# A change to a kernel

A Trainium2 kernel in raw Bass. Each change is traced through the code before it is run; then its result is given, and at the end why.

## The inputs

The reference program's inputs, by name, type and shape:

~~~text
L0_attn_a_x: float32 [4, 1024, 128]
L0_attn_a_W_DQ: float32 [128, 32]
L0_attn_a_W_UQ: float32 [32, 128]
L0_attn_a_W_QR: float32 [32, 64]
L0_attn_a_W_DKV: float32 [128, 32]
L0_attn_a_W_UK: float32 [32, 128]
L0_attn_a_W_UV: float32 [32, 128]
L0_attn_a_W_KR: float32 [128, 4]
L0_attn_a_W_O: float32 [128, 128]
L0_attn_b_Wc_down: float32 [128, 64]
L0_attn_b_Wq_up: float32 [64, 128]
L0_attn_b_Wkv_up: float32 [64, 16]
L0_attn_b_Wc_proj: float32 [128, 128]
L0_ffn_w_gate: int32 [384, 128]
L0_ffn_w_up: int32 [384, 128]
L0_ffn_w_down: int32 [128, 384]
L1_attn_a_Wl: float32 [32, 128]
L1_attn_a_bl: float32 [32]
L1_attn_a_Wb: float32 [32, 128]
L1_attn_a_Wc: float32 [128, 32]
L1_attn_a_Dp: float32 [128]
L1_attn_b_Wq: float32 [128, 128]
L1_attn_b_bq: float32 [128]
L1_attn_b_Wk: float32 [128, 128]
L1_attn_b_bk: float32 [128]
L1_attn_b_Wv: float32 [128, 128]
L1_attn_b_bv: float32 [128]
L1_attn_b_Wa: float32 [1, 128]
L1_attn_b_ba: float32 [1]
L1_attn_b_Wb: float32 [1, 128]
L1_attn_b_bb: float32 [1]
L1_attn_b_Wg: float32 [128, 128]
L1_attn_b_bg: float32 [128]
L1_attn_b_Wo: float32 [128, 128]
L1_attn_b_bo: float32 [128]
L1_ffn_scale: float32 [128]
L1_ffn_gate_w: float32 [16, 128]
L1_ffn_gate_b: float32 [16]
L1_ffn_mlp1_w: float32 [16, 256, 128]
L1_ffn_mlp1_b: float32 [16, 256]
L1_ffn_mlp2_w: float32 [16, 128, 128]
L1_ffn_mlp2_b: float32 [16, 128]
~~~

## The kernel

This version passes the check below. Parts that the changes do not touch are left out, as marked.

~~~python
from contextlib import ExitStack
import numpy as np
import concourse.bass as bass
from concourse import mybir
F32 = mybir.dt.float32
BF16 = mybir.dt.bfloat16
I32 = mybir.dt.int32
ALU = mybir.AluOpType
ACT = mybir.ActivationFunctionType
AX_X = mybir.AxisListType.X
P = 128
B, S, D = 4, 1024, 128
TOK = B * S
NT = TOK // P
TB = S // P
GW = 512
NG = TOK // GW
GT = GW // P
H, DH, DR = 16, 8, 4
HG = H // 4
LAT_A, LAT_B = 32, 64
HID = 384
HC = HID // P
NS = 32
E, TOPK = 16, 4
# ... lines 26 to 29 left out
PARTS = 3
# ... lines 31 to 33 left out
class Stage:
# ... lines 35 to 43 left out
    def sb(self, name, shape, dt=F32):
        return self.ctx.enter_context(self.nc.sbuf_tensor(f"{self.name}_{name}", shape, dt))
    def ps(self, name, shape, dt=F32):
        return self.ctx.enter_context(self.nc.psum_tensor(f"{self.name}_{name}", shape, dt))
    def sem(self, name):
        self.sems.append(self.nc.alloc_semaphore(f"{self.name}_{name}"))
        return self.sems[-1]
# ... lines 51 to 70 left out
def norm_stage(nc, name, X, XnT, C, gain=None):
    rms = gain is not None
    with Stage(nc, name) as st:
# ... lines 74 to 87 left out
        s_sum = st.sem("sum")
# ... lines 89 to 181 left out
def gated_mlp(nc, name, X, XnT, C, w_gate, w_up, w_down):
    scale = float(np.float32(1.0 / 127.0))
    with Stage(nc, name) as st:
# ... lines 185 to 203 left out
        weights = ((wgT, gate), (wuT, up), (wdT, down))
# ... lines 205 to 247 left out
        def _(dve):
# ... lines 249 to 251 left out
            for k, (wT, bank) in enumerate(weights):
                dve.wait_ge(s_turn, k + 1)
                src = bank[:, 0, 0:HC, :] if k == 2 else bank[:, 0, 0:HC * P].rearrange("p (c n) -> p c n", c=HC)
# ... lines 255 to 268 left out
SEGMENTS = [[(0, 0, 1024)], [(1, 0, 896), (7, 896, 128)], [(2, 0, 768), (6, 768, 256)],
            [(3, 0, 640), (5, 640, 384)], [(4, 0, 512)]]
NSEG = len(SEGMENTS)
ITS = B * HG
def width(k):
    return sum(w for _, _, w in SEGMENTS[k])
# ... lines 275 to 286 left out
def project_a(nc, name, XnT, C, W, scratch, V):
    with Stage(nc, name) as st:
# ... lines 289 to 296 left out
        NR = H * DR + DR
# ... lines 298 to 319 left out
        s_turned = st.sem("turned")
# ... lines 321 to 326 left out
        rows = (P, P, NR)
        block = st.block()
        @block.sync
        def _(sp):
# ... lines 331 to 336 left out
            with sp.Fori(0, NG // 2) as r:
                for u in range(2):
                    g = r * 2 + u
                    cols = slice(u * GW, (u + 1) * GW)
# ... lines 341 to 411 left out
        def _(act):
# ... lines 413 to 417 left out
            def step(r, u, final=False):
                g = r * 2 + u
                act.wait_ge(s_out[u], 16 * NOUT * (r + 1))
                for w, ready in ((0, s_q), (1, s_k), (2, s_turned)):
                    n = rows[w]
                    src = turned[:, :] if w == 2 else p_qk[:, w, :]
# ... lines 424 to 438 left out
        def _(dve):
# ... lines 440 to 442 left out
            with dve.Fori(0, NG // 2) as r:
                for u in range(2):
                    g = r * 2 + u
                    cols = slice(u * GW, (u + 1) * GW)
# ... lines 447 to 450 left out
                    for w in range(3):
                        n = rows[w]
                        src = turned[:, :] if w == 2 else p_qk[:, w, :]
# ... lines 454 to 459 left out
def attend(nc, name, rows, V, OT, C, scale, load, nload):
    with Stage(nc, name) as st:
        Q = st.sb("Q", [rows, 2, 4, S], BF16)
        K = st.sb("K", [rows, 2, 4, S], BF16)
        Pr = st.sb("Pr", [P, 3, 4, S])
        PR_SLOT = (0, 1, 2, 0, 1, 2, 0, 1, 2, 1)
        ago = [next(a for a in range(1, 2 * NSEG) if PR_SLOT[n - a] == PR_SLOT[n]) for n in range(2 * NSEG)]
        Vs = st.sb("Vs", [P, 2, TB, 4, 32])
        scores = st.ps("scores", [P, 3, S])
        summed = st.ps("summed", [P, S])
        SLOT = (0, 1, 2, 1)
        s_load = [st.sem("load0"), st.sem("load1")]
        s_set = st.sem("set")
        s_vs = st.sem("vs")
        s_scores = st.sem("scores")
        s_exp = st.sem("exp")
        s_clip = st.sem("clip")
        s_mask = st.sem("mask")
        s_sum = st.sem("sum")
        s_ot = st.sem("ot")
        SC0 = 2 * 4 * NSEG
        EX0 = 4
        SU0 = 2 * NSEG
        OT0 = 1
        LAST = ITS // 2 - 1
        block = st.block()
        @block.sync
        def _(sp):
            with sp.Fori(0, ITS // 2) as r:
                for u in range(2):
                    it = r * 2 + u
                    sp.wait_ge(s_scores, it * (4 * NSEG) + SC0 - 4 * NSEG)
                    load(sp, Q, K, it, u, s_load[u])
        @block.gpsimd
        def _(pool):
            pool.memset(Vs[:, :, :, :, :], 0.0).then_inc(s_set, 1)
            pool.wait_ge(s_set, 1)
            pool.memset(Vs[:, :, :, :, DH:DH + 1], 1.0).then_inc(s_set, 1)
            pool.wait_ge(s_set, 2)
            def values(it, u):
                pool.wait_ge(s_sum, it * NSEG + SU0 - NSEG)
                src = V[:, bass.ds(it, 1), :, :].squeeze(1).rearrange("p k (j d) -> p k j d", j=4)
                pool.tensor_copy(Vs[:, u, :, :, 0:DH], src).then_inc(s_vs, 1)
            def iteration(r, u, final=False):
                it = r * 2 + u
                for k in range(NSEG):
                    firsts = [c0 for _, c0, _ in SEGMENTS[k]]
                    n = len(firsts)
                    for j in range(4):
                        pool.wait_ge(s_clip, (it * NSEG + k) * 4 + j + 1)
                        w = Pr[:, PR_SLOT[NSEG * u + k], j, :]
                        if n == 2:
                            w = w.rearrange("p (a n) -> p a n", n=P)[:, 0:firsts[1] // P + 1:firsts[1] // P, :]
                        else:
                            w = w[:, 0:P].rearrange("p (a n) -> p a n", n=P)
                        pool.tensor_tensor(w, w, seen[n], ALU.mult).then_inc(s_mask, 1)
                    if k == 1 and not final:
                        values(it + 1, 1 - u)
# ... lines 518 to 525 left out
        def _(pe):
            def make_scores(it, u, k, j):
                n = it * (4 * NSEG) + (4 * k + j)
                pe.wait_ge(s_exp, n + (3 if j % 2 else 1))
                out = scores[:, SLOT[j], :]
                for kb, c0, w in SEGMENTS[k]:
                    keys = K[:, u, j, kb * P:(kb + 1) * P]
                    at = c0
                    while at < c0 + w:
                        end = min(c0 + w, (at // GW + 1) * GW)
                        q0 = kb * P + at - c0
                        mm = pe.matmul(out[:, at:end], keys, Q[:, u, j, q0:q0 + end - at], start=True, stop=True)
                        at = end
                mm.then_inc(s_scores, 1)
            def pieces(k):
                return [(kb, c0, a, b) for kb, c0, _ in SEGMENTS[k]
                        for a, b in ((kb * P, GW), (max(kb * P, GW), S)) if a < b]
            def sum_values(u, k, some):
                for kb, c0, q0, q1 in some:
                    for j in range(4):
                        mm = pe.matmul(summed[32 * j:32 * j + 32, q0:q1], Vs[:, u, kb, j, :],
                                       Pr[:, PR_SLOT[NSEG * u + k], j, c0 + q0 - kb * P:c0 + q1 - kb * P],
                                       start=(kb == 0), stop=(kb == (3 if q1 == GW else 4)),
                                       skip_group_check=True)
                return mm
            def loads(r, u):
                pe.wait_ge(s_load[u], nload * 16 * (r + 1))
            def group(it, u, k):
                return (it, u, k) if k < NSEG else (it + 1, 1 - u, k - NSEG)
            def iteration(r, u, final=False):
                it = r * 2 + u
                pe.wait_ge(s_vs, it + 1)
                for k in range(NSEG):
                    ahead = None if final and k + 2 >= NSEG else group(it, u, k + 2)
                    if ahead:
                        make_scores(*ahead, 1)
                        make_scores(*ahead, 2)
                    pe.wait_ge(s_mask, (it * NSEG + k) * 4 + 4)
                    if k == 0:
                        pe.wait_ge(s_ot, it + 1)
                    some = pieces(k)
                    cut = (len(some) + 1) // 2 if ago[(NSEG * u + k + 2) % (2 * NSEG)] > 2 else len(some)
                    mm = sum_values(u, k, some[:cut])
                    if cut == len(some):
                        mm.then_inc(s_sum, 1)
                    if ahead:
                        make_scores(*ahead, 3)
                    if k + 3 == NSEG and not final:
                        loads(r + u, 1 - u)
                    if not (final and k + 3 >= NSEG):
                        make_scores(*group(it, u, k + 3), 0)
                    if some[cut:]:
                        sum_values(u, k, some[cut:]).then_inc(s_sum, 1)
            pe.sem_inc(s_scores, SC0)
            pe.sem_inc(s_sum, SU0)
# ... lines 581 to 591 left out
        def _(act):
            act.sem_inc(s_exp, EX0)
            with act.Fori(0, ITS // 2) as r:
                for u in range(2):
                    it = r * 2 + u
                    for k in range(NSEG):
                        act.wait_ge(s_sum, it * NSEG + (k + 1 - ago[NSEG * u + k] + SU0))
                        for j in range(4):
                            n = it * (4 * NSEG) + (4 * k + j)
                            act.wait_ge(s_scores, n + 1 + SC0)
                            w = width(k)
                            act.activation(Pr[:, PR_SLOT[NSEG * u + k], j, 0:w], scores[:, SLOT[j], 0:w], ACT.Exp,
                                           scale=scale).then_inc(s_exp, 1)
        @block.vector
        def _(dve):
            lo, hi = float(np.exp(-CLIP * scale)), float(np.exp(CLIP * scale))
            def clip(it, u, k, heads):
                for j in heads:
                    dve.wait_ge(s_exp, it * (4 * NSEG) + (4 * k + j + 1 + EX0))
                    w = Pr[:, PR_SLOT[NSEG * u + k], j, 0:width(k)]
                    dve.tensor_scalar(w, w, lo, hi, ALU.max, ALU.min).then_inc(s_clip, 1)
            def read_sums(it):
                dve.wait_ge(s_sum, it * NSEG + (NSEG + SU0))
                dve.tensor_copy(OT[:, bass.ds(it, 1), :].squeeze(1), summed[:, :]).then_inc(s_ot, 1)
            def iteration(r, u):
                it = r * 2 + u
                for k in range(2, NSEG):
                    clip(it, u, k, range(4))
                clip(it + 1, 1 - u, 0, range(4))
                clip(it + 1, 1 - u, 1, (0, 1))
                read_sums(it)
                clip(it + 1, 1 - u, 1, (2, 3))
            dve.sem_inc(s_ot, OT0)
# ... lines 625 to 633 left out
def project_out(nc, name, X, OT, C, w_o, scratch):
    with Stage(nc, name) as st:
# ... lines 636 to 641 left out
        s_zero = st.sem("zero")
# ... lines 643 to 653 left out
        def _(sp):
            for j in range(4):
                row = 32 * j + DH
                sp.dma_start(scratch.sums[j:j + 1, :, :], OT[row:row + 1, :, :]).then_inc(s_even, 16)
# ... lines 658 to 660 left out
            src = w_o.rearrange("(g j d) n -> j d g n", g=HG, j=4)
            for j in range(4):
                sp.dma_start(wo[32 * j:32 * j + DH, :, :], src[j]).then_inc(s_w, 16)
# ... lines 664 to 666 left out
            for j in range(4):
                row = 32 * j + DH
                sp.dma_start(OT[row:row + 1, :, :], scratch.sums[j:j + 1, :, :]).then_inc(s_back, 16)
# ... lines 670 to 702 left out
        def _(dve):
# ... lines 704 to 707 left out
            def scale(r, u):
                g = r * 2 + u
                dve.wait_ge(s_y, g + 1)
                for hg in range(HG):
                    dve.wait_ge(s_fac, g * HG + (hg + 1))
                    o = OT[:, bass.ds(r * HG + hg, 1), u * GW:(u + 1) * GW].squeeze(1)
                    dve.tensor_tensor(heads[:, u, hg, :], factor[:, hg, :], o, ALU.mult).then_inc(s_heads, 1)
            def add(r, u):
                g = r * 2 + u
                dve.wait_ge(s_y, g + 3)
                xt = X[:, bass.ds(g * GT, GT), :]
# ... lines 719 to 728 left out
def attention_a(nc, name, X, XnT, C, W):
    scratch = Scratch(nc, name, True)
    with ExitStack() as ctx:
        V = ctx.enter_context(nc.sbuf_tensor(f"{name}_V", [P, ITS, TB, 4 * DH], F32))
        project_a(nc, f"{name}p", XnT, C, W, scratch, V)
        def load(sp, Q, K, it, u, sem):
            one = bass.ds(it, 1)
            for i in range(PARTS):
                qc = scratch.qc[one, i, :, :].squeeze(0).rearrange("(j d) t -> d j t", d=DH)
                qr = scratch.qr[one, i, :, :].squeeze(0).rearrange("(j d) t -> d j t", d=DR)
                kc = scratch.kc[one, :, :, :].squeeze(0).rearrange("i (j d) t -> i d j t", d=DH)
                kr = scratch.kr[one, :, :, :].squeeze(0)
                for m in range(PARTS):
                    a, b = (i * PARTS + m) * DH, QC + (i * PARTS + m) * DR
                    sp.dma_start(Q[a:a + DH, u, :, :], qc).then_inc(sem, 16)
                    sp.dma_start(Q[b:b + DR, u, :, :], qr).then_inc(sem, 16)
                    sp.dma_start(K[a:a + DH, u, :, :], kc[m]).then_inc(sem, 16)
                    sp.dma_start(K[b:b + DR, u, :, :],
                                 kr[m:m + 1].rearrange("i d t -> d i t").to_broadcast([DR, 4, S])).then_inc(sem, 16)
        OT = ctx.enter_context(nc.sbuf_tensor(f"{name}_OT", [P, ITS, S], F32))
        attend(nc, f"{name}s", QC + QR, V, OT, C, float((DH + DR) ** -0.5), load, 4 * PAIRS)
        project_out(nc, f"{name}o", X, OT, C, W['W_O'], scratch)
def project_b(nc, name, XnT, C, W, scratch, V):
    with Stage(nc, name) as st:
        wd = st.sb("wd", [P, LAT_B])
        wq = st.sb("wq", [LAT_B, P])
        wkv = st.sb("wkv", [LAT_B, 2 * DH])
# ... lines 756 to 758 left out
        p_lat = st.ps("p_lat", [LAT_B, GW])
        p_q = st.ps("p_q", [P, GW])
        p_k = st.ps("p_k", [DH, GW])
        p_v = st.ps("p_v", [P, GT, P])
# ... lines 763 to 775 left out
        rows = (P, DH)
# ... lines 777 to 779 left out
        def _(sp):
            for dst, src in ((wd, W['Wc_down']), (wq, W['Wq_up']), (wkv, W['Wkv_up'])):
                sp.dma_start(dst[:, :], src).then_inc(s_w, 16)
            sp.sem_inc(s_out[0], 16 * NOUT)
            sp.sem_inc(s_out[1], 16 * NOUT)
            with sp.Fori(0, NG // 2) as r:
                for u in range(2):
                    g = r * 2 + u
                    cols = slice(u * GW, (u + 1) * GW)
                    sp.wait_ge(s_p3, g * 2 + 4)
                    for hg in range(HG):
                        for w, dram, a, n in ((0, scratch.qc, 4 * DH * hg, 4 * DH), (1, scratch.kc, 0, DH)):
                            dst = dram[bass.ds(r * HG + hg, 1), :, :, cols].squeeze(0).rearrange("i e t -> e i t")
# ... lines 793 to 796 left out
        def _(pool):
            pool.sem_inc(s_p3, 2)
            with pool.Fori(0, NG // 2) as r:
                for u in range(2):
                    g = r * 2 + u
                    for w in range(2):
                        n = rows[w]
# ... lines 804 to 806 left out
        @block.tensor
        def _(pe):
            pe.wait_ge(s_w, 48)
            pe.sem_inc(s_v, 2)
            with pe.Fori(0, NG // 2) as r:
                for u in range(2):
                    g = r * 2 + u
                    pe.wait_ge(s_lats, g + 1)
                    pe.matmul(p_lat[:, :], wd[:, :], XnT[:, bass.ds(g * GW, GW)], start=True,
                              stop=True).then_inc(s_lat, 1)
                    pe.wait_ge(s_lats, g + 2)
                    pe.wait_ge(s_rest, g * 2 + 2)
                    pe.matmul(p_q[:, :], wq[:, :], lat[:, u, :], start=True, stop=True).then_inc(s_q, 1)
                    pe.matmul(p_k[:, :], wkv[:, 0:DH], lat[:, u, :], start=True, stop=True).then_inc(s_k, 1)
                    pe.wait_ge(s_vout, g + 1)
                    for i in range(GT):
                        mm = pe.matmul(p_v[:, i, 0:DH], lat[:, u, i * P:(i + 1) * P], wkv[:, DH:2 * DH],
                                       start=True, stop=True)
                    mm.then_inc(s_v, 1)
        @block.scalar
        def _(act):
            act.sem_inc(s_lats, 1)
            with act.Fori(0, NG // 2) as r:
                for u in range(2):
                    g = r * 2 + u
                    act.wait_ge(s_lat, g + 1)
                    act.wait_ge(s_v, g + 1)
                    act.copy(lat[:, u, :], p_lat[:, :]).then_inc(s_lats, 1)
                    act.wait_ge(s_out[u], 16 * NOUT * (r + 1))
                    for w, ready in ((0, s_q), (1, s_k)):
                        act.wait_ge(ready, g + 1)
                        act.copy(parts[0:rows[w], u, w, 0, :], banks[w][:, :]).then_inc(s_p1, 1)
                    for w in range(2):
                        n = rows[w]
                        act.wait_ge(s_rest, g * 2 + w + 3)
                        act.copy(parts[0:n, u, w, 1, :], rest[0:n, w, :]).then_inc(s_p2, 1)
        @block.vector
        def _(dve):
            dve.sem_inc(s_rest, 2)
            dve.sem_inc(s_vout, 1)
            with dve.Fori(0, NG // 2) as r:
                for u in range(2):
                    g = r * 2 + u
                    for w in range(2):
                        n = rows[w]
                        dve.wait_ge(s_p1, g * 2 + w + 1)
                        dve.wait_ge(s_p3, g * 2 + w + 1)
                        dve.tensor_tensor(rest[0:n, w, :], banks[w][:, :], parts[0:n, u, w, 0, :],
                                          ALU.subtract).then_inc(s_rest, 1)
                    dve.wait_ge(s_v, g + 3)
# ... lines 857 to 881 stand in the diff
        s_ones = st.sem("ones")
# ... lines 883 to 888 stand in the diff
        s_read = st.sem("read")
        s_top = st.sem("top")
# ... lines 891 to 899 stand in the diff
        @block.sync
        def _(sp):
            def load_rows(it, u):
                load(sp, Qm, Km, it, u, s_loadm[u])
            def send_and_load(it, u):
                load(sp, Q, K, it, u, s_load[u])
                sp.wait_ge(s_split, it * NSTEP + NSTEP)
                sp.dma_start(mx[:, bass.ds(it, 1), :, :].squeeze(1).rearrange("i j (k q) -> (j k) i q", q=P),
                             parts[:, :, :]).then_inc(s_mx, 16)
                sp.wait_ge(s_mx, it * 16 + 16)
                sp.dma_start(Q[QC:QC + PARTS, u, :, :], mx[:, bass.ds(it, 1), :, :].squeeze(1)).then_inc(s_load[u], 16)
            def iteration(r, u, rows_too=True):
                it = r * 2 + u
# ... lines 913 to 919 stand in the diff
            sp.wait_ge(s_rows, NUNIT)
            load_rows(2, 0)
            sp.wait_ge(s_ones, 1)
            send_and_load(0, 0)
            with sp.Fori(0, LAST - 1) as r:
                iteration(r, 0)
                iteration(r, 1)
            iteration(LAST - 1, 0)
            iteration(LAST - 1, 1, rows_too=False)
            iteration(LAST, 0, rows_too=False)
        @block.gpsimd
# ... lines 931 to 995 stand in the diff
                it = r * 2 + u
                units = iter(range(NUNIT if rows_too else 0))
# ... lines 998 to 1038 stand in the diff
            for it in range(2):
                pe.wait_ge(s_loadm[it], nload * 16)
                if it:
                    turn(0)
                    turned_is_read(0)
# ... lines 1044 to 1051 stand in the diff
            iteration(LAST, 0, rows_too=False)
# ... lines 1053 to 1099 stand in the diff
                    dve.tensor_copy(parts[:, i, :], src[:, :]).then_inc(s_split, 1)
                    if i < PARTS - 1:
                        dve.wait_ge(s_split, it * NSTEP + (2 * i + 2))
                        dve.tensor_tensor(rest[:, :], src[:, :], parts[:, i, :], ALU.subtract).then_inc(s_split, 1)
                        src = rest
            def iteration(r, u):
                it = r * 2 + u
# ... lines 1107 to 1113 stand in the diff
            with dve.Fori(0, LAST) as r:
                iteration(r, 0)
                iteration(r, 1)
            dve.wait_ge(s_mx, 16 * (ITS - 1))
            split(ITS - 1)
def attention_b(nc, name, X, XnT, C, W):
    scratch = Scratch(nc, name, False)
    with ExitStack() as ctx:
        V = ctx.enter_context(nc.sbuf_tensor(f"{name}_V", [P, ITS, TB, DH], F32))
        project_b(nc, f"{name}p", XnT, C, W, scratch, V)
        def load(sp, Q, K, it, u, sem):
            one = bass.ds(it, 1)
            kc = scratch.kc[one, :, :, :].squeeze(0)
            for i in range(PARTS):
                qc = scratch.qc[one, i, :, :].squeeze(0).rearrange("(j d) t -> d j t", d=DH)
                for m in range(PARTS):
                    a = (i * PARTS + m) * DH
                    sp.dma_start(Q[a:a + DH, u, :, :], qc).then_inc(sem, 16)
                    sp.dma_start(K[a:a + DH, u, 0, :], kc[m]).then_inc(sem, 16)
        OT = ctx.enter_context(nc.sbuf_tensor(f"{name}_OT", [P, ITS, S], F32))
        attend_shared(nc, f"{name}s", V, OT, C, float(DH ** -0.5), load, 2 * PAIRS, scratch.mx)
        project_out(nc, f"{name}o", X, OT, C, W['Wc_proj'], scratch)
def recurrence(nc, name, X, XnT, C, W):
    with Stage(nc, name) as st:
        wl = st.sb("wl", [NS, 2, P])
        wlT = st.sb("wlT", [P, 2, NS])
        wc = st.sb("wc", [P, B, NS])
        wcT = st.sb("wcT", [P, P])
        bl = st.sb("bl", [P, 1])
        dp = st.sb("dp", [P, 1])
        diag = st.sb("diag", [P, P])
        lam = st.sb("lam", [P, S])
        states = st.sb("states", [P, S])
        p_w = st.ps("p_w", [P, GW])
        z = st.ps("z", [P, S])
        bu = st.ps("bu", [P, S])
        y = st.ps("y", [P, 2, GT, P])
        s_w = st.sem("w")
        s_turn = st.sem("turn")
        s_wT = st.sem("wT")
        s_z = st.sem("z")
        s_bu = st.sem("bu")
        s_lam = st.sem("lam")
        s_scan = st.sem("scan")
        s_y = st.sem("y")
        s_res = st.sem("res")
        block = st.block()
        @block.sync
        def _(sp):
            sp.dma_start(wl[:, 0, :], W['Wl']).then_inc(s_w, 16)
# ... lines 1164 to 1169 left out
        def _(pe):
            pe.wait_ge(s_w, 16 * (3 + 2 * B))
            for k in range(2):
                pe.transpose(p_w[:, k * NS:(k + 1) * NS], wl[:, k, :], C["ident"][0:NS, 0:NS])
            pe.transpose(p_w[:, P:2 * P], wc[:, :, :], C["ident"][:, :]).then_inc(s_turn, 1)
            pe.wait_ge(s_wT, 3)
            for k, (dst, sem) in enumerate(((z, s_z), (bu, s_bu))):
                for half in range(2):
                    for b in range(B):
                        cols = slice(half * GW, (half + 1) * GW)
                        t0 = b * S + half * GW
                        mm = pe.matmul(dst[b * NS:(b + 1) * NS, cols], wlT[:, k, :], XnT[:, t0:t0 + GW],
# ... lines 1182 to 1184 left out
            for g in range(NG):
# ... lines 1186 to 1188 left out
                for i in range(GT):
                    t = g * GT + i
                    at = (t % TB) * P
                    pe.matmul(y[:, g % 2, i, :], states[b * NS:(b + 1) * NS, at:at + P],
# ... lines 1193 to 1200 left out
        def _(dve):
# ... lines 1202 to 1204 left out
            dve.tensor_scalar(diag[:, :], C["ident"][:, :], dp[:, 0:1], None, ALU.mult).then_inc(s_wT, 1)
            dve.wait_ge(s_bu, 1)
            dve.wait_ge(s_lam, 1)
            dve.tensor_tensor_scan(states[:, :], lam[:, :], bu[:, :], 0.0, ALU.mult, ALU.add).then_inc(s_scan, 1)
# ... lines 1209 to 1215 left out
class Experts:
    def __init__(self, nc, ctx):
        def sb(n, shape, dt=F32):
            return ctx.enter_context(nc.sbuf_tensor(f"experts_{n}", shape, dt))
# ... lines 1220 to 1226 left out
def load_experts(nc, name, C, W, EX):
    with Stage(nc, name) as st:
# ... lines 1229 to 1231 left out
        turned = st.ps("turned", [P, 2, GT, P])
        small = st.ps("small", [P, 2 * E])
        s_w = st.sem("w")
        s_zero = st.sem("zero")
# ... lines 1236 to 1238 left out
        NB = 2 * E // GT
        block = st.block()
        @block.sync
        def _(sp):
# ... lines 1243 to 1247 left out
            sp.dma_start(EX.gb[:, :], W['gate_b'].rearrange("(o e) -> o e", o=1).to_broadcast([P, E])).then_inc(s_w, 16)
        @block.tensor
        def _(pe):
            pe.wait_ge(s_w, 96)
            pe.transpose(small[:, 0:E], b1raw[:, :].rearrange("e (i s) -> e s i", s=2)[:, 0, :], C["ident"][0:E, 0:E])
            pe.transpose(small[:, E:2 * E], gw[:, :], C["ident"][0:E, 0:E]).then_inc(s_small, 1)
# ... lines 1254 to 1261 left out
        def _(dve):
# ... lines 1263 to 1265 left out
            dve.tensor_copy(EX.pick[:, :, :], C["pick_row"][:, :].rearrange("k (e o) -> k e o", o=1)
                            .to_broadcast([96, E, P])).then_inc(s_zero, 1)
        @block.scalar
        def _(act):
            for n in range(NB):
# ... lines 1271 to 1273 left out
                act.copy(dst[:, e:e + GT, :], turned[:, n % 2, :, :]).then_inc(s_out, 1)
def route(nc, name, XnT, C, EX, routeT, routes_b):
    with Stage(nc, name) as st:
# ... lines 1277 to 1289 left out
        s_far = st.sem("far")
# ... lines 1291 to 1294 left out
        s_four = st.sem("four")
        s_left = st.sem("left")
        s_diff = st.sem("diff")
        s_exp = st.sem("exp")
# ... lines 1299 to 1320 left out
        def _(act):
            act.wait_ge(s_diff, 1)
            act.activation(weight[:, :, :], diff[:, :, :], ACT.Exp).then_inc(s_exp, 1)
            for half in range(2):
# ... lines 1325 to 1327 left out
                act.copy(routeT[:, half * TOK // 2:(half + 1) * TOK // 2], turned[:, :]).then_inc(s_whole, 1)
        @block.vector
        def _(dve):
# ... lines 1331 to 1347 left out
            dve.wait_ge(s_exp, 1)
            dve.tensor_tensor(kept[:, :, :], weight[:, :, :], taken[:, :, :], ALU.mult).then_inc(s_step, 1)
            dve.wait_ge(s_step, 2)
            dve.reduce_sum(total[:, :], kept[:, :, :], AX_X).then_inc(s_step, 1)
# ... lines 1352 to 1354 left out
            dve.tensor_tensor(routes[:, :, :], kept[:, :, :], spread(inv[:, :], E), ALU.mult).then_inc(s_step, 1)
            dve.wait_ge(s_clear, 1)
            for half in range(2):
                cols = slice(half * TOK // 2, (half + 1) * TOK // 2)
                dve.wait_ge(s_whole, half + 1)
                src = routeT[:, cols]
                base = half * (PARTS + 2)
                for i in range(PARTS):
                    part = routes_b[i * ROUTE_AT:i * ROUTE_AT + E, cols]
                    if base + 2 * i:
                        dve.wait_ge(s_part, base + 2 * i)
                    dve.tensor_copy(part, src).then_inc(s_part, 1)
                    if i < PARTS - 1:
                        dve.wait_ge(s_part, base + 2 * i + 1)
                        dve.tensor_tensor(rest[:, i % 2, :], src, part, ALU.subtract).then_inc(s_part, 1)
                        src = rest[:, i % 2, :]
def experts(nc, name, X, XnT, C, EX, routeT, routes_b):
    with Stage(nc, name) as st:
# ... lines 1373 to 1428 left out
        def _(act):
            with act.Fori(0, NG // 2) as r:
                for u in range(2):
                    g = r * 2 + u
                    act.wait_ge(s_y, g * E + E)
                    act.copy(r_slot[:, u, :], routeT[:, bass.ds(g * GW, GW)]).then_inc(s_rs, 1)
# ... lines 1435 to 1440 left out
        def _(dve):
# ... lines 1442 to 1447 left out
            def weigh(g, e):
# ... lines 1449 to 1452 left out
                dve.scalar_tensor_tensor(out=hidden[:, e % 2, :], in0=glu[:, e % 2, :], scalar=LIMIT + 1.0,
                                         in1=r_all[:, e % 2, :], op0=ALU.mult, op1=ALU.mult).then_inc(s_hid, 1)
# ... lines 1455 to 1484 left out
def delta_project(nc, name, XnT, C, W, Kt, Vt, Gt, qT, wo, cols):
    with Stage(nc, name) as st:
# ... lines 1487 to 1514 left out
        s_sum = st.sem("sum")
# ... lines 1516 to 1624 left out
def delta_invert(nc, name, C, Kt, cols, TT, WT, LT):
    LANES = 4
    with Stage(nc, name) as st:
        def lanes(n):
            return [st.sb(f"{n}{v}", [P, B, P]) for v in range(LANES)]
        kn, kb, kT, kbT, mt, prod = map(lanes, ("kn", "kb", "kT", "kbT", "mt", "prod"))
# ... lines 1631 to 1645 left out
        def mask(n):
            return C[n][:, :].rearrange("p (o n) -> p o n", o=1).to_broadcast([P, B, P])
# ... lines 1648 to 1658 left out
                    pool.tensor_tensor(lad[v][:, :, :], mask("after"), scalars(cols["la"], c), ALU.mult).then_inc(s_in[v], 1)
# ... lines 1660 to 1751 left out
                    dve.tensor_tensor(xt[v][:, :, :], mask("ident"), xt[v][:, :, :], ALU.subtract).then_inc(s_dve[v], 1)
# ... lines 1753 to 1769 left out
        Ss = st.sb("S", [P, B, P])
# ... lines 1771 to 1806 left out
                    pool.tensor_tensor(kd[:, u, :, :], chunk(Kt, c), scalars(cols["after"], c), ALU.mult).then_inc(s_in, 1)
# ... lines 1808 to 1926 left out
def delta_rule(nc, name, X, XnT, C, W):
    with ExitStack() as ctx:
        def sb(n, shape):
            return ctx.enter_context(nc.sbuf_tensor(f"{name}_{n}", shape, F32))
        cols = {n: sb(n, [P, NT]) for n in ("la", "beta", "inv", "upto", "after", "whole")}
        wo = sb("wo", [P, P])
        Kt, Vt, Gt = (sb(n, [P, NT, P]) for n in ("K", "V", "G"))
# ... lines 1934 to 1950 left out
def constants():
    p = np.arange(P)
    keys, queries = p[:, None], p[None, :]
# ... lines 1954 to 1972 left out
def build(nc, I, consts, out):
    with ExitStack() as ctx:
        X = ctx.enter_context(nc.sbuf_tensor("X", [P, NT, D], F32))
        C = {n: ctx.enter_context(nc.sbuf_tensor(f"c_{n}", list(a.shape), F32)) for n, a in consts.items()
             if n not in ("cos", "sin")}
# ... lines 1978 to 1982 left out
        for n, s in enumerate(STAGES):
# ... lines 1984 to 1996 left out
            if s == "m":
# ... lines 1998 to 2002 left out
                with nc.sbuf_tensor(f"routeT{n}", [E, TOK], F32) as routeT, \
                        nc.sbuf_tensor(f"routes{n}", [96, TOK], BF16) as routes_b:
# ... lines 2005 to 2031 left out
~~~

## The check

Each version is built for the chip and then run in the instruction-level simulator with its race detector on. The run must end, and the outputs must be finite and agree with the reference within bounds. A version can fail by a data race, a semaphore race, a deadlock, NaN or inf, wrong values, a read of memory that it has not written, or a refusal by the build. The simulator fills memory that was never written with NaN and refuses most reads of bytes that still belong to an earlier tile. The race detector takes semaphore waits and drains, with what follows from them, as order. Queue order serves between TensorE's matmuls and transposes, except in the row-tile case below; on another engine it does not order a compute instruction's write after an earlier compute instruction's read, whatever the distance. It also counts as data races, when nothing orders them, two engines on one PSUM bank and 32-partition quadrant, reads included; two matmuls from different row tiles of one tiling mode into one bank and quadrant; and two Pool instructions in which different Q7 cores both read or both write the same 16 partitions, the cores being counted from each operand's start partition. A wait on an engine's compute instruction covers its earlier compute instructions. Most reads of SBUF or PSUM bytes last written under another tensor's name are refused, padding included.

## Change 1, to the kernel above

~~~diff
--- before.py
+++ after.py
@@ -857,25 +857,40 @@
                     dst = V[:, bass.ds(r * HG, HG), u * GT:(u + 1) * GT, :]
                     src = p_v[:, :, 0:DH].rearrange("p (o i) e -> p o i e", o=1).to_broadcast([P, HG, GT, DH])
                     dve.tensor_copy(dst, src).then_inc(s_vout, 1)
-ROW_UNITS = [[(7, 0, 4)], [(7, 4, 4)], [(6, 0, 4)], [(6, 4, 3), (0, 0, 1)], [(5, 0, 4)],
-             [(5, 4, 2), (1, 0, 2)], [(4, 0, 4)], [(4, 4, 1), (2, 0, 3)], [(3, 0, 4)]]
-NUNIT = 4 * len(ROW_UNITS)
+FAR_ROWS = [[(7, 0, 4)], [(6, 0, 4)], [(5, 0, 4)], [(4, 0, 4)],
+            [(7, 4, 3), (5, 4, 1)], [(6, 4, 2), (2, 0, 2)], [(3, 0, 3), (1, 0, 1)]]
+NUNIT = TB + 4 * len(FAR_ROWS)
+NEAR, SPLIT_QUAD = (0, 3), 2
+BLOCKS = [[(k, k * P, P) for k in range(4)],
+          [(0, 128, 384), (2, 384, 128)],
+          [(1, 256, 256), (5, 768, 256)],
+          [(k, k * P, P) for k in range(4, 8)],
+          [(4, 640, 384), (6, 896, 128)],
+          [(0, 512, 512)], [(1, 512, 512)], [(2, 512, 512)], [(3, 512, 512)]]
+NB = len(BLOCKS)
+SUM_ORDER = [[(1, 0), (1, 1)], [(2, 0)], [(0, m) for m in range(4)], [(4, 0), (4, 1)], [(2, 1), (5, 0)],
+             [(3, m) for m in range(4)], [(6, 0)], [(7, 0)], [(8, 0)]]
+LAST_SUM = [max(p for p in range(NB) for q, _ in SUM_ORDER[p] if q == i) for i in range(NB)]
+LOW_SUMS = 3
+SUM_LAG = 2
 def attend_shared(nc, name, V, OT, C, scale, load, nload, mx):
     with Stage(nc, name) as st:
         Q = st.sb("Q", [QC + PARTS, 2, 4, S], BF16)
         K = st.sb("K", [QC + PARTS, 2, 1, S], BF16)
         Qm = st.sb("Qm", [QC, 2, 4, S], BF16)
         Km = st.sb("Km", [QC, 2, 1, S], BF16)
-        Pr = st.sb("Pr", [P, 2, 4, S])
-        Vs = st.sb("Vs", [P, 2, TB, 1, 32])
-        top = st.sb("top", [P, 4, TB, 2])
+        NPR = 6
+        Pr = st.sb("Pr", [P, NPR, 4, GW])
+        Vs = st.sb("Vs", [P, 2, TB, 32])
+        top = st.sb("top", [P, 4, TB, 3])
         M = st.sb("M", [P, 4 * TB])
         neg = st.sb("neg", [4 * TB, P])
         rest = st.sb("rest", [4 * TB, P])
         parts = st.sb("parts", [4 * TB, PARTS, P], BF16)
-        scores = st.ps("scores", [P, 2, S])
-        summed = st.ps("summed", [P, S])
-        rows = st.ps("rows", [P, 2, GW])
+        scores = st.ps("scores", [P, 2, 2, GW])
+        summed = st.ps("summed", [P, GW])
+        NR = 3
+        rows = st.ps("rows", [P, NR, GW])
         s_load = [st.sem("load0"), st.sem("load1")]
         s_loadm = [st.sem("loadm0"), st.sem("loadm1")]
         s_set = st.sem("set")
@@ -883,6 +898,7 @@
         s_vs = st.sem("vs")
         s_scores = st.sem("scores")
         s_exp = st.sem("exp")
+        s_mask = st.sem("mask")
         s_sum = st.sem("sum")
         s_ot = st.sem("ot")
         s_rows = st.sem("rows")
@@ -891,9 +907,9 @@
         s_turned = st.sem("turned")
         s_split = st.sem("split")
         s_mx = st.sem("mx")
-        SC0 = 2 * 4 * NSEG
+        SC0 = 4 * NB
         EX0 = 2
-        SU0 = 2 * NSEG
+        SU0 = NB
         NSTEP = 2 * PARTS
         LAST = ITS // 2 - 1
         block = st.block()
@@ -913,7 +929,7 @@
                 if rows_too:
                     sp.wait_ge(s_rows, it * NUNIT + 2 * NUNIT)
                     load_rows(it + 3, 1 - u)
-                sp.wait_ge(s_scores, it * (4 * NSEG) + SC0)
+                sp.wait_ge(s_scores, it * (2 * NB) + SC0)
                 send_and_load(it + 1, 1 - u)
             load_rows(0, 0)
             load_rows(1, 1)
@@ -931,65 +947,86 @@
         def _(pool):
             pool.memset(K[:, :, :, :], 1.0).then_inc(s_ones, 1)
             pool.memset(top[:, :, :, :], LOWEST).then_inc(s_top, 1)
-            pool.memset(Vs[:, :, :, :, :], 0.0).then_inc(s_set, 1)
+            pool.memset(Vs[:, :, :, :], 0.0).then_inc(s_set, 1)
             pool.wait_ge(s_set, 1)
-            pool.memset(Vs[:, :, :, :, DH:DH + 1], 1.0).then_inc(s_set, 1)
+            pool.memset(Vs[:, :, :, DH:DH + 1], 1.0).then_inc(s_set, 1)
             pool.wait_ge(s_set, 2)
+            zero = pool.to_reg(0.0)
             with pool.Fori(0, ITS // 2) as r:
                 for u in range(2):
                     it = r * 2 + u
-                    pool.wait_ge(s_sum, it * NSEG + SU0 - NSEG)
-                    src = V[:, bass.ds(it, 1), :, :].squeeze(1).rearrange("p k (j d) -> p k j d", j=1)
-                    pool.tensor_copy(Vs[:, u, :, :, 0:DH], src).then_inc(s_vs, 1)
+                    def mask(i):
+                        for h in range(2):
+                            pool.wait_ge(s_exp, it * (2 * NB) + (2 * i + h + 1 + EX0))
+                            w = Pr[:, (NB * u + i) % NPR, 2 * h:2 * h + 2, :].rearrange("p k (j n) -> p (k j) n", n=P)
+                            pool.affine_select(w, w, [[0, 8], [1, P]], ALU.is_ge, zero, base=0,
+                                               channel_multiplier=-1).then_inc(s_mask, 1)
+                    pool.wait_ge(s_sum, it * NB + SU0 - NB)
+                    src = V[:, bass.ds(it, 1), :, :].squeeze(1)
+                    pool.tensor_copy(Vs[:, u, :, 0:DH], src).then_inc(s_vs, 1)
+                    for i in NEAR:
+                        mask(i)
         @block.tensor
         def _(pe):
-            def make_scores(it, u, k, j):
-                n = it * (4 * NSEG) + (4 * k + j)
-                pe.wait_ge(s_exp, n + 1)
-                out = scores[:, j % 2, :]
-                for kb, c0, w in SEGMENTS[k]:
-                    keys = K[:, u, 0, kb * P:(kb + 1) * P]
-                    at = c0
-                    while at < c0 + w:
-                        end = min(c0 + w, (at // GW + 1) * GW)
-                        q0 = kb * P + at - c0
-                        mm = pe.matmul(out[:, at:end], keys, Q[:, u, j, q0:q0 + end - at], start=True, stop=True)
-                        if at == c0:
-                            mm = pe.matmul(out[:, at:at + P], C["ident_b"][:, :], C["neg_kq_b"][:, :],
-                                           start=False, stop=True, skip_group_check=True)
-                        at = end
+            def make_scores(it, u, i, h):
+                pe.wait_ge(s_exp, it * (2 * NB) + (2 * i + h + 1))
+                if i in NEAR:
+                    for m in (2 * h, 2 * h + 1):
+                        kb, q0, w = BLOCKS[i][m]
+                        mm = pe.matmul(scores[:, h, m % 2, :], K[:, u, 0, kb * P:(kb + 1) * P], Q[:, u, :, q0:q0 + w],
+                                       start=True, stop=True)
+                else:
+                    at = 0
+                    for kb, q0, w in BLOCKS[i]:
+                        for j in (2 * h, 2 * h + 1):
+                            mm = pe.matmul(scores[:, h, j % 2, at:at + w], K[:, u, 0, kb * P:(kb + 1) * P],
+                                           Q[:, u, j, q0:q0 + w], start=True, stop=True)
+                        at += w
                 mm.then_inc(s_scores, 1)
             def make_rows(it, u, c):
-                j, unit = c // len(ROW_UNITS), ROW_UNITS[c % len(ROW_UNITS)]
                 pe.wait_ge(s_read, it * NUNIT + (c + 1))
-                at = 0
-                for qb, kb, n in unit:
-                    end = at + n * P
-                    mm = pe.matmul(rows[:, c % 2, at:end], Qm[:, u, j, qb * P:(qb + 1) * P],
-                                   Km[:, u, 0, kb * P:(kb + n) * P], start=True, stop=True)
-                    if kb + n == qb + 1:
-                        mm = pe.matmul(rows[:, c % 2, end - P:end], C["ident_b"][:, :], C["neg_qk_b"][:, :],
-                                       start=False, stop=True, skip_group_check=True)
-                    at = end
+                if c < TB:
+                    for j in range(4):
+                        pe.matmul(rows[:, c % NR, j * P:(j + 1) * P], Qm[:, u, j, c * P:(c + 1) * P],
+                                  Km[:, u, 0, c * P:(c + 1) * P], start=(j == 0), stop=False, skip_group_check=True)
+                    far = C["neg_qk_b"][:, :].rearrange("p (a n) -> p a n", a=1).to_broadcast([P, 4, P])
+                    mm = pe.matmul(rows[:, c % NR, :], C["ident_b"][:, :], far, start=False, stop=True,
+                                   skip_group_check=True)
+                else:
+                    j, unit = (c - TB) % 4, FAR_ROWS[(c - TB) // 4]
+                    at = 0
+                    for qb, kb, n in unit:
+                        end = at + n * P
+                        mm = pe.matmul(rows[:, c % NR, at:end], Qm[:, u, j, qb * P:(qb + 1) * P],
+                                       Km[:, u, 0, kb * P:(kb + n) * P], start=True, stop=True)
+                        at = end
                 mm.then_inc(s_rows, 1)
             def turn(it):
                 pe.wait_ge(s_top, it + 2)
-                pe.transpose(rows[0:4 * TB, 1, 0:P], M[:, :], C["ident"][:, :]).then_inc(s_turned, 1)
+                pe.transpose(rows[0:4 * TB, NR - 1, 0:P], M[:, :], C["ident"][:, :]).then_inc(s_turned, 1)
             def turned_is_read(it):
                 pe.wait_ge(s_split, it * NSTEP + 1)
-            def pieces(k):
-                return [(kb, c0, a, b) for kb, c0, _ in SEGMENTS[k]
-                        for a, b in ((kb * P, GW), (max(kb * P, GW), S)) if a < b]
-            def sum_values(u, k, some, some_rows):
-                for n, (kb, c0, q0, q1) in enumerate(some):
-                    if n:
+            def sum_values(it, u, p, some_rows):
+                for i in sorted({q for q, _ in SUM_ORDER[p]}):
+                    if i in NEAR:
+                        pe.wait_ge(s_mask, it * 4 + (2 + 2 * NEAR.index(i)))
+                    else:
+                        pe.wait_ge(s_exp, it * (2 * NB) + (2 * i + 2 + EX0))
+                if p in (0, LOW_SUMS):
+                    pe.wait_ge(s_ot, it * 2 + (1 if p == 0 else 2))
+                if p == 0:
+                    pe.wait_ge(s_vs, it + 1)
+                for n, (i, m) in enumerate(SUM_ORDER[p]):
+                    if n and n == len(SUM_ORDER[p]) // 2:
                         some_rows(1)
+                    kb, q0, w = BLOCKS[i][m]
+                    at = sum(x[2] for x in BLOCKS[i][:m])
                     for j in range(4):
-                        mm = pe.matmul(summed[32 * j:32 * j + 32, q0:q1], Vs[:, u, kb, 0, :],
-                                       Pr[:, (u + k) % 2, j, c0 + q0 - kb * P:c0 + q1 - kb * P],
-                                       start=(kb == 0), stop=(kb == (3 if q1 == GW else 4)),
-                                       skip_group_check=True)
-                return mm
+                        slot = (NB * u + i) % NPR
+                        pr = Pr[:, slot, m, j * P:(j + 1) * P] if i in NEAR else Pr[:, slot, j, at:at + w]
+                        mm = pe.matmul(summed[32 * j:32 * j + 32, q0 % GW:q0 % GW + w], Vs[:, u, kb, :], pr,
+                                       start=(n == 0 and p in (0, LOW_SUMS)), stop=True, skip_group_check=True)
+                mm.then_inc(s_sum, 1)
             def loads(r, u):
                 pe.wait_ge(s_load[u], (nload + 1) * 16 * (r + 1))
             def iteration(r, u, final=False, rows_too=True):
@@ -998,41 +1035,28 @@
                 def some_rows(n):
                     for _ in range(n):
                         c = next(units, None)
+                        if c == 0:
+                            pe.wait_ge(s_loadm[u], nload * 16 * (r + 2))
+                        if c == NR - 1:
+                            turned_is_read(it + 1)
                         if c is not None:
                             make_rows(it + 2, u, c)
-                pe.wait_ge(s_vs, it + 1)
-                for k in range(NSEG):
-                    ahead = (it, u, k + 1) if k + 1 < NSEG else (it + 1, 1 - u, 0)
-                    scored = k + 1 < NSEG or not final
+                for p in range(NB):
+                    i = p + SUM_LAG
+                    ahead = (it, u, i) if i < NB else (it + 1, 1 - u, i - NB)
+                    scored = i < NB or not final
+                    if i == NB and scored:
+                        loads(r + u, 1 - u)
                     if scored:
-                        if k + 1 == NSEG:
-                            loads(r + u, 1 - u)
                         make_scores(*ahead, 0)
-                        some_rows(1 if k else 0)
-                        make_scores(*ahead, 1)
-                    if k == 0 and not final:
+                    if p == 0 and not final:
                         turn(it + 1)
-                    some_rows(1 if k else 0)
-                    pe.wait_ge(s_exp, (it * NSEG + k) * 4 + 4 + EX0)
-                    if k == 0:
-                        pe.wait_ge(s_ot, it + 1)
-                        if rows_too:
-                            pe.wait_ge(s_loadm[u], nload * 16 * (r + 2))
-                            turned_is_read(it + 1)
-                    some = pieces(k)
-                    cut = (len(some) + 1) // 2
-                    mm = sum_values(u, k, some[:cut], some_rows)
-                    some_rows(2)
-                    if scored:
-                        make_scores(*ahead, 2)
-                    if some[cut:]:
-                        some_rows(1)
-                        mm = sum_values(u, k, some[cut:], some_rows)
-                    mm.then_inc(s_sum, 1)
                     some_rows(1)
                     if scored:
-                        make_scores(*ahead, 3)
+                        make_scores(*ahead, 1)
                     some_rows(1)
+                    sum_values(it, u, p, some_rows)
+                    some_rows(2 if len(SUM_ORDER[p]) == 1 else 1)
                 some_rows(NUNIT)
             pe.sem_inc(s_scores, SC0)
             pe.sem_inc(s_sum, SU0)
@@ -1044,8 +1068,9 @@
                 for c in range(NUNIT):
                     make_rows(it, it, c)
             loads(0, 0)
-            for j in range(4):
-                make_scores(0, 0, 0, j)
+            for i in range(SUM_LAG):
+                for h in range(2):
+                    make_scores(0, 0, i, h)
             with pe.Fori(0, LAST) as r:
                 iteration(r, 0)
                 iteration(r, 1)
@@ -1053,47 +1078,56 @@
             iteration(LAST, 1, final=True, rows_too=False)
         @block.scalar
         def _(act):
-            def weights(it, u, k):
-                act.wait_ge(s_sum, it * NSEG + (k - 1 + SU0))
-                for j in range(4):
-                    act.wait_ge(s_scores, it * (4 * NSEG) + (4 * k + j + 1 + SC0))
-                    w = width(k)
-                    act.activation(Pr[:, (u + k) % 2, j, 0:w], scores[:, j % 2, 0:w], ACT.Exp,
+            def weights(it, u, i):
+                before = LAST_SUM[(i - NPR) % NB] + 1 - (NB if i < NPR else 0)
+                act.wait_ge(s_sum, it * NB + (before + SU0))
+                for h in range(2):
+                    act.wait_ge(s_scores, it * (2 * NB) + (2 * i + h + 1 + SC0))
+                    act.activation(Pr[:, (NB * u + i) % NPR, 2 * h:2 * h + 2, :], scores[:, h, :, :], ACT.Exp,
                                    scale=scale).then_inc(s_exp, 1)
-            def iteration(r, u, final=False):
-                it = r * 2 + u
-                for k in range(1, NSEG):
-                    weights(it, u, k)
+            def keep_sums(it, p, cols):
+                act.wait_ge(s_sum, it * NB + (p + SU0))
+                act.copy(OT[:, bass.ds(it, 1), cols].squeeze(1), summed[:, :]).then_inc(s_ot, 1)
+            def iteration(it, u, final=False):
+                for i in range(SUM_LAG, NB):
+                    weights(it, u, i)
+                    if i == LOW_SUMS + SUM_LAG - 1:
+                        keep_sums(it, LOW_SUMS, slice(0, GW))
                 if not final:
-                    weights(it + 1, 1 - u, 0)
-                act.wait_ge(s_sum, it * NSEG + (NSEG + SU0))
-                act.copy(OT[:, bass.ds(it, 1), :].squeeze(1), summed[:, :]).then_inc(s_ot, 1)
+                    for i in range(SUM_LAG):
+                        weights(it + 1, 1 - u, i)
+                keep_sums(it, NB, slice(GW, S))
             act.sem_inc(s_exp, EX0)
             act.sem_inc(s_ot, 1)
-            weights(0, 0, 0)
+            for i in range(SUM_LAG):
+                weights(0, 0, i)
             with act.Fori(0, LAST) as r:
-                iteration(r, 0)
-                iteration(r, 1)
-            iteration(LAST, 0)
-            iteration(LAST, 1, final=True)
+                iteration(r * 2, 0)
+                iteration(r * 2 + 1, 1)
+            iteration(ITS - 2, 0)
+            iteration(ITS - 1, 1, final=True)
         @block.vector
         def _(dve):
             def maxima(it):
                 dve.wait_ge(s_top, it + 1)
                 for c in range(NUNIT):
-                    j, unit = c // len(ROW_UNITS), ROW_UNITS[c % len(ROW_UNITS)]
                     dve.wait_ge(s_rows, it * NUNIT + (c + 1))
-                    at = 0
-                    for qb, kb, n in unit:
-                        end = at + n * P
-                        ins = dve.reduce_max(top[:, j, qb, kb // 4:kb // 4 + 1], rows[:, c % 2, at:end], AX_X)
-                        at = end
+                    if c < TB:
+                        ins = dve.reduce_max(top[:, :, c, 0], rows[:, c % NR, :].rearrange("p (j n) -> p j n", j=4),
+                                             AX_X)
+                    else:
+                        j, unit = (c - TB) % 4, FAR_ROWS[(c - TB) // 4]
+                        at = 0
+                        for qb, kb, n in unit:
+                            end = at + n * P
+                            ins = dve.reduce_max(top[:, j, qb, kb // 4 + 1:kb // 4 + 2], rows[:, c % NR, at:end], AX_X)
+                            at = end
                     ins.then_inc(s_read, 1)
-                dve.wait_ge(s_read, it * NUNIT + (NUNIT + 2))
+                dve.wait_ge(s_read, it * NUNIT + (NUNIT + NR))
                 dve.reduce_max(M[:, :], top[:, :, :, :].rearrange("p j k b -> p (j k) b"), AX_X).then_inc(s_top, 1)
             def split(it):
                 dve.wait_ge(s_turned, it + 1)
-                dve.tensor_scalar(neg[:, :], rows[0:4 * TB, 1, 0:P], -1.0, None, ALU.mult).then_inc(s_split, 1)
+                dve.tensor_scalar(neg[:, :], rows[0:4 * TB, NR - 1, 0:P], -1.0, None, ALU.mult).then_inc(s_split, 1)
                 src = neg
                 for i in range(PARTS):
                     dve.wait_ge(s_split, it * NSTEP + (2 * i + 1))
@@ -1107,7 +1141,7 @@
                 dve.wait_ge(s_mx, it * 16 + 16)
                 split(it + 1)
                 maxima(it + 2)
-            dve.sem_inc(s_read, 2)
+            dve.sem_inc(s_read, NR)
             maxima(0)
             split(0)
             maxima(1)
~~~

### Trace

1. The diff in order.
- Tables: ROW_UNITS becomes FAR_ROWS with NUNIT = 8 + 28 = 36; BLOCKS (NB = 9), SUM_ORDER, LAST_SUM, LOW_SUMS = 3 and SUM_LAG = 2 are new.
- Buffers: Pr has 6 slots of [4, 512], Vs loses a dim, top gets 3 columns, scores is [2, 2, 512], summed is 512 wide, rows has 3 banks.
- Semaphores: s_mask is new; SC0 = 36, SU0 = 9, s_read starts at 3.
- Sync: the score wait uses 2*NB per iteration.
- Pool: causal masking by `affine_select` on Pr, and the Vs copy.
- Tensor: make_scores, make_rows, turn, sum_values and the loop are rewritten.
- Scalar: weights and two `keep_sums` per iteration.
- Vector: maxima handles diagonal units and far units.

2. Coverage. Key block 0 needs queries 0..1023: block 0 gives 0..127, block 1 gives 128..511, block 5 gives 512..1023. Key 1: 128..255, 256..511 and 512..1023. Key 2: 256..383, 384..511, 512..1023. Key 3: 384..511, 512..1023. Key 4: 512..639 and 640..1023; key 5: 640..767 and 768..1023; key 6: 768..895 and 896..1023; key 7: its diagonal. SUM_ORDER names every piece once; block 2 is split between p=1 and p=4. FAR_ROWS gives row block 7 keys 0..6, 6 keys 0..5, 5 keys 0..4, and 4, 3, 2, 1 the rest. No gap or overlap.

3. Space. PSUM is 4 + 1 + 3 = 8 banks. In SBUF the B stage now holds about 92 KiB, plus V 4 KiB and OT 64 KiB. The A stage, with 88 KiB, V 16 KiB and OT 64 KiB, is larger and already fits around the same outer tensors. Fits.

4. Can a score bank be overwritten before exp reads it? `pe.wait_ge(s_exp, it * (2 * NB) + (2 * i + h + 1))` with 2 preloaded means half-block n waits for half-block n-2, the previous user of `scores[:, h]`. For n=2 the wait is 3, met after exp 0. ACT waits n + 1 + 36, exactly after that half's matmuls. Different h means different banks.

In non-near blocks, two starts in one bank clear bits but leave the earlier finished columns, and nothing accumulates there. The Trainium skill's PSUM page says `first_mm` clears bits, not data. Harmless.

5. Are Pr slots reused early? Slot is (9u+i)%6; 18 is a multiple of 6, so global block n uses n%6. `before` for i=0 is LAST_SUM[3]+1-9 = -3: previous sums through p=5. For i=5 it is 0, all previous sums. For i=6 it is 3 (block 0 finished at p=2), i=7 gives 1, i=8 gives 5 (block 2 finished at p=4). At it=0, i=0 asks for 6 against preload 9. Each wait names the true last reader.

Pool's in-place access also precedes it, because PE waits `s_mask` before summing a near block: it*4+2 for block 0 and it*4+4 for block 3, against two increments per mask.

6. Is the mask right? In a near block, `Pr[:, slot, m, j*P:...]` holds the key block of its entry m and head j; PE writes m = 2h, 2h+1 with Q of all four heads, 512 columns, matching. The predicate n - p >= 0 keeps query at or after key, and the view [P, 8, 128] has even strides. It reads and writes SBUF on Pool with the same partitions on both sides, so no core crosses.

Exp now sees scores above the diagonal before masking, with a maximum taken only over allowed keys. Could these be inf? `affine_select` replaces the value rather than multiplying, so even inf would leave Pr; a difference above roughly 88/0.354 = 250 would be needed. The input magnitudes are not printed, so this stays a small risk.

7. Accumulation in summed. At p=0 the first piece has start for each j, with columns 128..511 in quadrant j. That clears the whole bank for that quadrant; columns 0..127 are first written at p=2 by (0,0) with clear bits, so it overwrites; everything else adds. At p=3, (4,0) starts columns 128..511; columns 0..127 come from p=4 (5,0), first overwriting, and later pieces add. All columns are written in each half.

Refill: p=3 waits s_ot it*2+2, with 1 preloaded, thus the low copy of this iteration; p=0 waits it*2+1, both copies of the previous one. ACT and PE are therefore apart on that bank.

8. Deadlock through `keep_sums`. ACT does the low copy after weights(4), and waits for sum p=2. PE makes scores 4 at p=2 before sum 2, so weights(4) can run. At p=3, scores 5 needs exp of block 4, already ahead of the copy; sum 3 then waits for the copy. The high copy comes after next weights 0 and 1, whose scores are made at p=7 and p=8; their Pr waits need previous sums to p=5 and p=3. At next p=0, scores 2 needs exp of block 1, also ahead of the copy. No cycle. Pool's Vs copy follows masks of block 3 one iteration earlier; Vs slot reuse waits s_sum 9*it, every sum of it-2.

9. Rows. Unit c waits it*36+c+1 with 3 preloaded, so unit c-3 is read; 36%3 = 0 keeps the banks aligned. Turn writes bank 2 after s_top it+2, which follows the M reduction and all reads. The next use of bank 2 is c=2, and `if c == NR - 1: turned_is_read(it + 1)` closes it; c=0 and c=1 use other banks. Turn comes at p=0 before any row unit.

The load wait moved to c==0, with the old value. Diagonal units start once, j=1..3 overwrite clear bits, and the mask matmul adds over all 512 columns with a zero-step moving operand. A 3-D PE operand against a 2-D output already occurs in `pe.transpose(p_w[:, P:2 * P], wc[:, :, :], ...)`.

10. Vector. Diagonal units write `top[:, :, c, 0]`, four values from [P,4,128]; far units use columns 1 and 2, never the same element twice. Unused elements keep LOWEST from the memset. Reuse waits s_top it+1, and M waits s_read it*36+39, all 36 reads plus 3. M is rewritten only after split(it+1) has waited for the transpose.

11. Sync. `it * (2 * NB) + SC0` at it=1 is 54 = 36 + 18: every score of it=0 done before Q slot 0 is reloaded. PE asks for that load at i == NB, once. Split needs turn, which PE issues at p=0, ahead of that load wait. No cycle.

12. Weighing. No certain fault was found. The riskiest new access is the exp into a rotating Pr slot while Pool and PE still use the old block; `act.wait_ge(s_sum, it * NB + (before + SU0))` closes it, together with PE's s_mask wait. The remaining doubts are the unmasked exp and the builder's view of `affine_select`. The forecast is that it passes.

Verdict before the run: it passes the check (chance of passing: 80 in 100).

### Result

The version produced NaN or inf.

~~~text
NonfiniteError: dt.float32@attn2s_scores_set:[[2048, 128], [1, 1024]]_acted has 1653 nonfinite elements, 1.261138916015625%
~~~

## Trying a fix

Step 6 named it and dismissed it. `attn2s_scores` with `[1, 1024]` is one half `scores[:, h, :, :]`; its 1653 nonfinite `acted` elements arise inside exp, before `affine_select`. The near branch dropped the `neg_kq_b` matmul, so above-diagonal scores need masking before exp.

~~~diff
--- before.py
+++ after.py
@@ -974,6 +974,9 @@
                     for m in (2 * h, 2 * h + 1):
                         kb, q0, w = BLOCKS[i][m]
-                        mm = pe.matmul(scores[:, h, m % 2, :], K[:, u, 0, kb * P:(kb + 1) * P], Q[:, u, :, q0:q0 + w],
-                                       start=True, stop=True)
+                        pe.matmul(scores[:, h, m % 2, :], K[:, u, 0, kb * P:(kb + 1) * P], Q[:, u, :, q0:q0 + w],
+                                  start=True, stop=True)
+                        later = C["neg_kq_b"][:, :].rearrange("p (a n) -> p a n", a=1).to_broadcast([P, 4, P])
+                        mm = pe.matmul(scores[:, h, m % 2, :], C["ident_b"][:, :], later, start=False, stop=True,
+                                       skip_group_check=True)
                 else:
                     at = 0
~~~

Each near bank receives the mask over all four heads before `s_scores` rises, so forbidden scores go far below the row maximum and exp gives about zero. The increment stays on the half's last matmul; no count, wait or buffer changes. The broadcast operand has the form `make_rows` already uses. Far blocks hold only allowed keys. What remains is a later fault that the stop at exp hid, which the traced waits make unlikely. Chance of passing: 88 in 100.

The patched version passed the check.

The run confirms that masking before `ACT.Exp` removes the nonfinite activations; it was not run on a chip. That `C["neg_kq_b"]` lies far enough below the scores rests on left-out lines. The patch cures the fault and adds eight matmuls per iteration. It gives up Pool as the only place of the causal mask: `affine_select` stays, most likely no longer needed, since `attend_shared` before the change masked on PE alone. While it stays, the `s_mask` waits are needed, for they order its writes to `Pr` before the reads by PE.

## Why change 1 failed

An exponential with a subtracted maximum is bounded only over the elements which that maximum covers. With scale 8^-0.5, an excess above roughly 251 overflows fp32 `Exp`. Before the change the PE mask lowered the future keys in `scores` as well as in `rows`. Whether a chip would be harmed is unclear: if `affine_select` replaces values outright, the inf vanishes, but that was not run.

The trace in hindsight. Step 6 reached the place and the threshold: "Exp now sees scores above the diagonal before masking, with a maximum taken only over allowed keys." It then let the suspicion go with "`affine_select` replaces the value rather than multiplying, so even inf would leave Pr", and called the rest a small risk.

That tested whether inf survives to the output, while the check refuses it at the activation that makes it.

Printed code showed the danger: the diff removes the mask matmul from the scores and keeps one for the maxima. `attend` does not vouch for the new order. There the mask comes after `Exp` too, but no maximum is subtracted and a `clip` stands between.

Step 12 repeated the doubt but ranked the reuse of Pr slots above it. The counts of steps 4 and 5, on which that reuse rests, hold, and the patched version passes with them unchanged.

To carry over. When a mask moves from before an exponential to after it, check that the subtracted maximum also covers the elements now left unmasked, or that another bound keeps them below overflow. If neither holds, the exponential can overflow, and a later select does not satisfy a check that inspects intermediate results.
